# A change to a kernel

A Trainium2 kernel in raw Bass. Each change is traced through the code before it is run; then its result is given, and at the end why.

## The inputs

From the reference program:

~~~python
kernel_name = 'mk_vit_tower_cls_d1_tok_img256_r4_d1f86f'
~~~

The reference program's inputs, by name, type and shape:

~~~text
x: float32 [64, 64, 64, 1]
cls_tok: float32 [1, 1, 64]
L0_tok_p_w: float32 [3, 32]
L0_tok_p_b: float32 [32]
L0_tok_fw1: float32 [4, 32, 32, 12, 12, 2]
L0_tok_fw2: float32 [4, 32, 32, 12, 12, 2]
L0_tok_w_w: float32 [4, 32, 32]
L0_tok_w_b: float32 [4, 32]
L0_tok_bn_g: float32 [4, 32]
L0_tok_bn_b: float32 [4, 32]
L0_tok_q_w: float32 [32, 1]
L0_tok_q_b: float32 [1]
L0_attn_kln_weight: float32 [8, 1, 8]
L0_attn_kln_bias: float32 [8, 1, 8]
L0_attn_vln_weight: float32 [8, 1, 8]
L0_attn_vln_bias: float32 [8, 1, 8]
L0_ffn_router_w: float32 [8, 64]
L0_ffn_w1: float32 [8, 64, 64]
L0_ffn_b1: float32 [8, 64]
L0_ffn_w2: float32 [8, 64, 64]
L0_ffn_b2: float32 [8, 64]
~~~

## The kernel

This version passes the check below. Parts that the changes do not touch are left out, as marked.

~~~python
import numpy as np
import concourse.bass as bass
from concourse import mybir
from contextlib import ExitStack
BATCH, SIDE, CHANNELS, LAYERS = 64, 64, 32, 4
KX_HALF, KY = 12, 12
KX = 2 * KX_HALF
KYH = KY // 2
POSITIONS = SIDE * SIDE
SAMPLES = BATCH * POSITIONS
QUAD = 4
QUADS = BATCH // QUAD
FEATURE_ROWS = 3
FEATURED = 28
PASSES = LAYERS - 1
# ... lines 16 to 18 left out
DIM = HEADS * HEAD_DIM
EXPERTS = 8
TOKENS = SIDE + 1
LN_EPS = 1e-5
SLOTS = BATCH // 2 + 1
# ... lines 24 to 65 left out
def shape_tables():
# ... lines 67 to 71 left out
    average = (p[:, None] % 32 == p[None, :] % 32).astype(np.float32) / QUAD
# ... lines 73 to 77 left out
    sign = np.zeros((128, 1), np.float32)
    sign[0:32], sign[32:64] = 0.5, -0.5
    real = (p < 32).astype(np.float32)[:, None]
    lone = np.where(p < 64, -0.25, 0.0).astype(np.float32)[:, None]
# ... lines 82 to 88 left out
def tower_kernel(nc, images, p_rows, p_cols, mode_w, conv_w, conv_t, layer_cols, q_cols, cls_tok, head_rows,
# ... lines 90 to 96 left out
    AX = mybir.AxisListType
    dram = lambda name, shape: nc.dram_tensor(name, shape, fp32, kind="Internal").ap()
    maps_d = dram("maps", [PASSES, QUADS, 128, POSITIONS])
    half_d = dram("half_inverse", [2, QUADS, KY, 4, 16, QUAD * CHANNELS])
# ... lines 101 to 104 left out
    with ctx:
        def sem(name):
            return ctx.enter_context(nc.semaphore(name))
        def sems(name, n=2):
            return [sem(f"{name}{i}") for i in range(n)]
# ... lines 110 to 113 left out
        arena = ctx.enter_context(nc.sbuf_tensor("arena", [128, ARENA], fp32))
        ps = ctx.enter_context(nc.psum_tensor("ps", [128, 8, 512], fp32))
        view = lambda at, n: arena[:, at:at + n]
        A_MODES = 0
        A_RING = A_MODES + BATCH * KY * KX_HALF
        A_OUT = A_RING + HELD * 768
        A_P = A_OUT + 2 * POSITIONS
        A_G = A_P + POSITIONS
# ... lines 122 to 155 left out
        def take(n):
            top[0] += n
            return view(top[0] - n, n)
# ... lines 159 to 166 left out
        ident, average, image_of = masks[:, 0:128], masks[:, 128:256], masks[:, 256:288]
        head_mask, falling, split_rows = masks[:, 288:352], masks[:, 352:360], masks[:, 360:392]
        sign, real, ones, line = masks[:, 392:393], masks[:, 393:394], masks[:, 394:395], masks[:, 395:459]
        lone = masks[:, 459:460]
# ... lines 171 to 173 left out
        lcols = [take(3) for _ in range(LAYERS)]
        qcols = take(2)
        p0, prow = take(32), take(32)
        pcol = take(4)
# ... lines 178 to 185 stand in the diff
        first_row, junk_row = take(64), take(64)
        cols2, pair_sums = take(2), take(2)
        (x2_sum, m_sum, w01, zero_sum, r1, r2, r3, mean, var, root, inv, t2, t4, qp, q4, qbias, eps_col,
         skip_sum, square_sum, unused, f1, f2, f3, f4) = (take(1) for _ in range(24))
        scale = [take(1) for _ in range(LAYERS)]
        shift = [take(1) for _ in range(LAYERS)]
        placed = take(124)
        expconv = take(FEATURED * CHANNELS)
        mode_q = take(32)
# ... lines 195 to 200 stand in the diff
        layer_in = sem("layer_in")
        tables_in, late_in, zeroed, grids_in = sem("tables_in"), sem("late_in"), sem("zeroed"), sem("grids_in")
# ... lines 203 to 206 left out
        spread_full_0, spread_ev_0 = sem("first_full"), sems("first_ev")
        first_st = sem("first_st")
        feats_zero, f_in = sem("feats_zero"), sems("f_in", FEATS)
        modes_st, last_st, late_st = sems("modes_st"), sem("last_st"), sem("late_st")
        w_in, signed = sems("w_in", KY), sem("signed")
        mix_full, mix_ev, mix_sq = sem("mix_full"), sem("mix_ev"), sem("mix_sq")
        x2_full, x2_ev = sem("x2_full"), sem("x2_ev")
        kx_turned, pads_zero = sem("kx_turned"), sem("pads_zero")
        ix_full, ix_ev, ix_st = sem("ix_full"), sems("ix_ev"), sems("ix_st", 4)
        cols_ready, cols_full, var_ready, root_ready = (sem("cols_ready"), sem("cols_full"), sem("var_ready"),
# ... lines 217 to 223 stand in the diff
        clipped, sums_zero = sem("clipped"), sem("sums_zero")
        h_turned, y_full, y_turned = sem("h_turned"), sem("y_full"), sem("y_turned")
# ... lines 226 to 230 left out
        kl_in, xl_full, xl_ev, xl_st, gl_in = sem("kl_in"), sem("xl_full"), sem("xl_ev"), sem("xl_st"), sems("gl_in")
        stream_in, fin_full = sems("stream_in", 7), sem("fin_full")
        bank_full, bank_ev, line_st = sem("bank_full"), sem("bank_ev"), sems("line_st")
# ... lines 234 to 284 left out
        stored = sem("stored")
# ... lines 286 to 296 left out
        LOGITS = 6
# ... lines 298 to 596 left out
        def vector_chain(dve, links):
            def link(ins):
                links[0] += 1
                ins.then_inc(vchain, 1)
                dve.wait_ge(vchain, links[0])
# ... lines 602 to 720 left out
            for p in range(EXPERTS // 2):
                for j, (at, n) in enumerate(SPREAD):
# ... lines 723 to 725 left out
                    src = ps[:, b:b + 2, :].rearrange("p b n -> p (b n)")[:, 0:n]
# ... lines 727 to 738 left out
        UP = (*range(QUADS),)
        DOWN = (14, 15, 12, 13, 8, 9, 10, 11, 4, 5, 6, 7, 0, 1, 2, 3)
        BACK = (2, 3, 0, 1, 12, 13, 14, 15, 8, 9, 10, 11, 4, 5, 6, 7)
        ORDER = (UP, DOWN, BACK)
# ... lines 743 to 754 left out
        def mixed(l, p):
            return bounce(l)[:, 2048 * (p % 2):2048 * (p % 2) + 2048]
        def kxin(l, p):
            return bounce(l)[:, 4096 + 2048 * (p % 2):6144 + 2048 * (p % 2)]
        SETS = {}
        order = []
        for q in range(QUADS + 1):
            for h in range(2):
                if q < QUADS:
                    order.append(("out", q, h))
                if q:
                    order.append(("next", q - 1, h))
# ... lines 767 to 769 left out
        def set_of(l, kind, q, h):
            return PER_PASS * l + SETS[kind, q, h]
# ... lines 772 to 778 stand in the diff
        def group_of(l, n):
# ... lines 780 to 787 stand in the diff
            steps = []
            for u in range(KY):
                for turn in range(2):
# ... lines 791 to 807 stand in the diff
        def skip_bank(l, u):
            return 6 if u == 1 or (l == PASSES and u % 2) else 4
        def half_stored(l, p):
            return 64 * (KYH // 2 * l + p // 2)
        def staged(l, batch):
            return (256 * (2 * l + 2), (512 + 16 * POOLS) * l + 256)[batch % 2]
        def per_map(l):
            return 128 if l < PASSES - 1 else 32
        def stores(l, n):
            return sum(MOVED * per_map(i) for i in range(l)) + n * per_map(l)
        def loads(l, n):
# ... lines 819 to 827 stand in the diff
            shared = batch == LAST and a > 0
            n = 0
            for t in range(2):
                for j in range(2):
                    for r in range(2):
                        for m in range(2):
# ... lines 834 to 837 left out
                            src = stage[batch % 2][64 * t + 32 * j:64 * t + 32 * j + 32, q % 4:q % 4 + n_quads]\
                                .rearrange("p q (s a n) -> p (q s) a n", s=2, n=72)[:, :, 2 * r + m, :]
                            dst = modes_run[64 * m + 32 * r:64 * m + 32 * r + 32, 4 * q:4 * (q + n_quads), t]\
                                .rearrange("p (q j) n -> p j q n", j=2)[:, j]
                            eng.dma_start(dst, src).then_inc((modes_st[batch % 2], last_st, late_st)[part], 16)
        def last_tile(eng, t):
            for r in range(4):
                eng.dma_start(g_last[64 * t + r:64 * t + 4 * KY:4], line_d[:, t, r]).then_inc(gl_in[t], 16)
        def spectra_placed(eng, l):
            if l == 0:
                eng.wait_ge(modes_st[0], 256)
                eng.wait_ge(first_st, 256)
            else:
                for s in range(2):
                    eng.wait_ge(modes_st[s], (256 * (1 + 2 * l), (512 + 16 * POOLS) * l)[s])
                eng.wait_ge(last_st, 16 * SPS * l)
                eng.wait_ge(late_st, 16 * ACTS * l)
        block = ctx.enter_context(nc.Block())
        @block.sync
        def _(sp):
            for dst, src in ((img[0:BATCH, :], images), (fy.rearrange("p h n -> p (h n)"), fy_d), (fx, fx_d),
                             (masks, masks_d), (p0, p_rows[0:1, :].broadcast_to([128, 32]))):
                sp.dma_start(dst, src).then_inc(tables_in, 16)
# ... lines 861 to 863 left out
            for row in (BATCH, 96):
                sp.dma_start(img[row:row + FEATURE_ROWS, :], grids_d).then_inc(grids_in, 16)
# ... lines 866 to 877 left out
            for j in range(QUAD):
                for r in range(2):
                    for m in range(2):
                        at = 144 * (2 * r + m)
# ... lines 882 to 896 stand in the diff
                    blocks = dst.rearrange("(g c) (j n) -> j c g n", g=4, j=QUAD)
                    for j in range(QUAD):
                        src = half(h_out(l, i), h)[32 * j:32 * j + 32].rearrange("c (g n) -> c g n", g=4)
                        sp.dma_start(blocks[j], src).then_inc(map_st[i % 2], 16)
                else:
                    sp.dma_start(dst, half(h_out(l, i), h)).then_inc(map_st[i % 2], 16)
# ... lines 903 to 905 left out
            def g_load(l, i):
                q = ORDER[l][i]
                for t in range(2):
                    sp.dma_start(gtile[i % 3][64 * t:64 * t + 4 * KY],
                                 half_d[t, q].rearrange("y r g n -> (y r) g n"))\
# ... lines 911 to 928 stand in the diff
                    sp.wait_ge(map_st[s], stores(l, 0))
                for j in range(2):
                    sp.wait_ge(ix_st[2 + j], half_stored(l, KYH - 1) + 64)
                for i in range(QUADS - KEPT):
                    for h in range(2):
                        for pair in range(2):
                            sp.wait_ge(a_free[pair], set_of(l, "out", i, h) + 1)
                        sp.wait_ge(clipped, quad_of(l, i) + 1)
# ... lines 937 to 939 left out
                    if i + 3 < QUADS:
                        g_load(l, i + 3)
            for l in range(PASSES):
                mix(l)
                layer_pass(l)
                sp.wait_ge(xs_ev, 2 * QUADS * (l + 1))
                place_part(sp, l, LAST, 2, 2, 1)
            def stream_load(k):
                sp.dma_start(stream[slot(k)], maps_d[PASSES - 1, CONSUMED[k]]).then_inc(stream_in[slot(k)], 16)
            for s in range(2):
                sp.wait_ge(map_st[s], stores(PASSES, 0))
            for pair in range(2):
                sp.wait_ge(a_full[pair], PER_PASS * PASSES)
            stream_load(2)
            stream_load(3)
            sp.wait_ge(x2_ev, mode_of(LAYERS - 1, 6) + 1)
            stream_load(4)
            sp.wait_ge(x2_full, mode_of(LAYERS - 1, KY - 1) + 1)
# ... lines 958 to 965 left out
            sp.wait_ge(fin_full, QUADS)
# ... lines 967 to 973 left out
        def _(pool):
# ... lines 975 to 984 left out
            for l in range(LAYERS):
                for j in range(QUAD):
                    pool.dma_start(wbd[l][32 * j:32 * j + 32, 32 * j:32 * j + 32], conv_w[l]).then_inc(layer_in, 16)
                if l == 0:
                    for dst, src in ((fyt.rearrange("p h n -> p (h n)"), fyt_d),
                                     (fx2.rearrange("p r n -> p (r n)"), fx2_d), (ix, ix_d), (iy, iy_d),
                                     (qcols, q_cols)):
                        pool.dma_start(dst, src).then_inc(layer_in, 16)
# ... lines 993 to 1001 left out
            for j in range(QUAD):
                for r in range(2):
                    for m in range(2):
                        at = 144 * (2 * r + m)
                        dst = modes_run[64 * m + 32 * r:64 * m + 32 * r + 32, 0:32]\
# ... lines 1007 to 1011 left out
            def place(l, batch):
                parts = ((0, 2), (2, 2)) if batch == LAST else ((0, 4),)
                for a, n_quads in parts:
                    pool.wait_ge(xs_ev, 2 * quad_of(l, 4 * batch + a + n_quads - 1) + 2)
                    if batch == 0:
                        pool.wait_ge(x2_full, mode_of(l, KY - 1) + 1)
                    place_part(pool, l, batch, a, n_quads, 0)
            for l in range(LAYERS):
# ... lines 1020 to 1022 left out
                if l < PASSES:
                    pool.wait_ge(mix_full, mode_of(l, 0) + 1)
                    pool.wait_ge(signed, 2 * (KY * l + HELD))
                    for s in range(2):
                        pads = mixed(l, s).rearrange("p (b x) -> p b x", b=BATCH)[:, :, KX:32]
                        nc.gpsimd.memset(pads, 0.0).then_inc(pads_zero, 1)
# ... lines 1029 to 1034 stand in the diff
                        weights(l + 1, ky)
                    for ky in range(HELD):
                        negate(l + 1, ky)
                    for batch in range(QUADS // 4):
# ... lines 1039 to 1049 left out
            for ri in range(2):
                for m in range(2):
                    row = 32 * ri + 12 * m
# ... lines 1053 to 1066 left out
            pool.wait_ge(fin_full, QUADS)
            nc.gpsimd.memset(cls_pad, 0.0).then_inc(pad_zero, 1)
        @block.scalar
        def _(act):
# ... lines 1071 to 1075 left out
            for h in range(2):
                act.wait_ge(part_full, h + 1)
                for ri in range(2):
                    src = ps[0:64, 2 * h:2 * h + 2, 0:384].rearrange("p b (c n) -> p n b c", c=4)
# ... lines 1080 to 1083 left out
            def spect_part(copy, h):
                src = ps[:, 4 + h, 0:288].rearrange("p (y t a k) -> p t y a k", t=2, a=4, k=KX_HALF)
# ... lines 1086 to 1089 left out
            spect_part(nc.scalar.copy, 0).then_inc(spect_a, 1)
# ... lines 1091 to 1093 left out
            for q in range(0, QUADS, 2):
                act.wait_ge(spread_full_0, q + 1)
                first_evac(nc.scalar.copy, q).then_inc(spread_ev_0[0], 1)
# ... lines 1097 to 1101 left out
            def mix(l):
                for what, n, part in mix_order(l):
                    if what == "half" and part:
                        i = mode_of(l, n)
                        act.wait_ge(mix_full, i + 1)
                        if n >= 4 and l < PASSES:
                            act.wait_ge(x2_ev, i - 3)
                            act.wait_ge(kx_turned, 2 * (KYH * l + n // 2 - 1))
                        src = ps[:, 2 * (n % 2):2 * (n % 2) + 2, 0:384]
                        nc.scalar.copy(mixed_target(l, n), src.rearrange("p m (b k) -> p m b k", b=BATCH))\
                            .then_inc(mix_ev, 1)
                        act.wait_ge(mix_ev, i + 1)
                        nc.scalar.activation(src, src, ACT.Square, accum_out=sums_oo[:, n:n + 1] if n else unused)\
# ... lines 1115 to 1123 stand in the diff
                if q >= 2:
                    act.wait_ge(map_st[q % 2], stores(l, q // 2))
                    act.wait_ge(h_turned, 2 * quad_of(l, q - 2) + 2)
                for pair in range(2 if h else 1):
                    act.wait_ge(a_full[pair], set_of(l, "out", q, h) + 1)
                    nc.scalar.activation(half(h_out(l, q), h)[:, 1024 * pair:1024 * pair + 1024],
                                         ps[:, 2 * pair:2 * pair + 2, :].rearrange("p b n -> p (b n)"), ACT.Relu,
                                         bias=shift[l], scale=scale[l]).then_inc(a_free[pair], 1)
            def square(l, q, h):
                for pair in range(2 if h else 1):
                    act.wait_ge(a_full[pair], set_of(l, "next", q, h) + 1)
                    src = ps[:, 2 * pair:2 * pair + 2, :]
                    i = 4 * q + 2 * h + pair
                    nc.scalar.activation(src, src, ACT.Square, accum_out=sums_x2[:, i:i + 1])\
                        .then_inc(a_free[pair], 1)
# ... lines 1139 to 1187 left out
        def _(pe):
# ... lines 1189 to 1226 left out
            def mode_products(l, u, turn):
                i, s, p, h = mode_of(l, u), u % 2, u // 2, u % 2
                pe.wait_ge(signed, 2 * mode_of(l, 2 * p + 1) + 2)
                if u >= 2:
                    pe.wait_ge(mix_sq, i - 1)
# ... lines 1232 to 1241 left out
                elif i:
                    pe.wait_ge(x2_ev, i - 1 if u in (1, 2) or l == PASSES else i)
# ... lines 1244 to 1247 left out
                                            wbd[l][rows, 64 * m:64 * m + 64], modes[rows, :, e, p, 6 * h:6 * h + 6],
                                            start=True, stop=True)
# ... lines 1250 to 1266 stand in the diff
                                            start=True, stop=True)
# ... lines 1268 to 1274 stand in the diff
                    pe.wait_ge(gam_read, 1)
                else:
                    for s in range(2):
                        pe.wait_ge(a_free[s], PER_PASS * l)
                    pe.wait_ge(xs_ev, 2 * QUADS * l)
                for what, n, part in mix_order(l):
                    if what == "half":
                        mode_products(l, n, part)
                    elif what == "inverse":
                        inverse(l, n)
                    elif what == "sums":
                        sums(l)
# ... lines 1287 to 1294 stand in the diff
                        rows = slice(32 * r, 32 * r + 32)
                        at = 2048 * h + 512 * x
# ... lines 1297 to 1299 left out
            def out_set(l, q, h):
# ... lines 1301 to 1312 left out
                else:
                    u, at = QUAD * q // FEATURED, 128 * (q % (FEATURED // QUAD))
                    pe.wait_ge(conv_exp, 1)
                    pe.wait_ge(f_in[u], 16 * 8)
                    for pair in range(2):
                        free_pair(l, "out", q, h, pair)
                        for g in (2 * pair, 2 * pair + 1):
# ... lines 1320 to 1326 stand in the diff
                        pe.wait_ge(turn_done, 2 * (2 * quad_of(l, q) + h) + i - 1)
                    for n in range(2):
                        for half_x, b in turn:
                            rows = slice(64 * half_x, 64 * half_x + 48)
                            at = 256 * n + 128 * half_x
                            last = nc.tensor.matmul(ps[:, b, at:at + 128], gtile[s][rows, 4 * b + 2 * h + n, :],
                                                    iy[rows, :], start=False, stop=(i >= 2 and n == 1))
                    last.then_inc(a_full[i - 2] if i >= 2 else turn_done, 1)
            def next_set(l, q, h):
                for pair in range(2):
                    free_pair(l, "next", q, h, pair)
                    blocks32(wbd[l + 1], h_out(l, q), h, pair, True).then_inc(a_full[pair], 1)
            def y_transform(l, q, yh):
                n = quad_of(l, q)
                pe.wait_ge(h_turned, 2 * n + 2)
# ... lines 1342 to 1347 stand in the diff
                        here = turned[rows, 2048 * yh:2048 * yh + 2048]
                        src = here.rearrange("p (h g n) -> p g h n", h=2, g=4)[:, x]
                        last = nc.tensor.matmul(ps[32 * x:32 * x + 32, 4 + r, :], fyt[rows, yh, :], src,
                                                start=(yh == 0), stop=(yh == 1))
                if yh:
# ... lines 1353 to 1440 left out
        def _(dve):
            links = [0]
            def link(ins):
                links[0] += 1
                ins.then_inc(vchain, 1)
                dve.wait_ge(vchain, links[0])
            tt, ts, stt = nc.vector.tensor_tensor, nc.vector.tensor_scalar, nc.vector.scalar_tensor_tensor
            ttr = nc.vector.tensor_tensor_reduce
            nc.vector.memset(img[64:128, :], 0.0).then_inc(zeroed, 1)
            nc.vector.memset(prow, 0.0).then_inc(zeroed, 1)
            nc.vector.memset(conv_all, 0.0).then_inc(zeroed, 1)
            nc.vector.memset(prt, 0.0).then_inc(zeroed, 1)
# ... lines 1453 to 1458 stand in the diff
            dve.wait_ge(zeroed, 5)
            nc.vector.transpose(first_map.rearrange("p (h c x) -> p x h c", h=2, x=SIDE),
                                img.rearrange("p (x h y) -> p x h y", h=2, x=SIDE)).then_inc(img_turned, 1)
            exp3 = expand.rearrange("p (b c) -> p b c", c=CHANNELS)
            link(tt(exp3, ident[:, 0:BATCH].unsqueeze(2).broadcast_to([128, BATCH, CHANNELS]),
                    p0.unsqueeze(1).broadcast_to([128, BATCH, CHANNELS]), ALU.mult))
            tt(exp3, exp3, prow.unsqueeze(1).broadcast_to([128, BATCH, CHANNELS]), ALU.add).then_inc(exp_ready, 1)
# ... lines 1466 to 1468 left out
            for h in range(2):
                dve.wait_ge(part_full, h + 1)
                for ri in range(2):
                    src = ps[64:128, 2 * h:2 * h + 2, 0:384].rearrange("p b (c n) -> p n b c", c=4)
# ... lines 1473 to 1479 left out
            src = ps[:, 5, 0:288].rearrange("p (y t a k) -> p t y a k", t=2, a=4, k=KX_HALF)
# ... lines 1481 to 1492 left out
            tt(gam[0:BATCH, 0:1], square_sum[0:BATCH], f2[0:BATCH], ALU.add).then_inc(gam_ready, 1)
# ... lines 1494 to 1528 left out
            def pairs_of(l, u, o):
                own, held = scratch(l)
                link(ttr(out=held[0:64, 0], in0=o[0:64, 0], in1=o[0:64, 1], scale=1.0, scalar=0.0, op0=ALU.mult,
                         op1=ALU.add, accum_out=pair_sums[0:64, u:u + 1]))
            def mode_sums(l, u):
# ... lines 1534 to 1538 left out
                if u == 0:
                    own, held = scratch(l)
# ... lines 1541 to 1546 left out
                for m in range(2):
                    x2 = ps[:, b + m, 0:384].rearrange("p (b k) -> p b k", b=BATCH)
                    last = ttr(out=x2, in0=o[:, m], in1=x2, scale=1.0, scalar=0.0, op0=ALU.mult, op1=ALU.add,
                               accum_out=sums_ox[:, 2 * u + m:2 * u + m + 1])
                last.then_inc(x2_ev, 1)
            def first_sums(l):
                own, held = scratch(l)
                if l:
                    link(ttr(out=by_y, in0=junk_row, in1=junk_row, scale=1.0, scalar=0.0, op0=ALU.mult, op1=ALU.add,
                             accum_out=skip_sum))
# ... lines 1557 to 1560 left out
                link(ttr(out=first_row, in0=junk_row, in1=junk_row, scale=1.0, scalar=0.0, op0=ALU.mult, op1=ALU.add,
                         accum_out=zero_sum))
            def squares_of_first(l):
                own, held = scratch(l)
                pairs_of(l, 0, own)
                link(ttr(out=held, in0=own, in1=own, scale=1.0, scalar=0.0, op0=ALU.mult, op1=ALU.add,
                         accum_out=sums_oo[:, 0:1]))
            def turn_kx(l, p):
                if p == 0:
# ... lines 1570 to 1583 stand in the diff
                    link(stt(out=by_x, in0=moments[:, 1], scalar=256.0, in1=moments[:, 1], op0=ALU.mult, op1=ALU.mult))
# ... lines 1585 to 1612 stand in the diff
                link(stt(out=shift[l], in0=scale[l], scalar=t2, in1=lcols[l][:, 2:3], op0=ALU.mult, op1=ALU.add))
                dve.sem_inc(norm_ready, 1)
            def mix(l):
                for what, n, part in mix_order(l):
                    if what == "half" and part:
# ... lines 1618 to 1635 stand in the diff
                if q >= 2:
                    dve.wait_ge(map_st[q % 2], stores(l, q // 2))
                dst = half(h_out(l, q), 0)[:, 1024:2048]
                dve.wait_ge(a_full[1], set_of(l, "out", q, 0) + 1)
                ts(dst, ps[:, 2:4, :].rearrange("p b n -> p (b n)"), scale[l], shift[l], ALU.mult, ALU.add)\
                    .then_inc(a_free[1], 1)
                dve.wait_ge(a_free[1], set_of(l, "out", q, 0) + 1)
                ts(dst, dst, 0.0, None, ALU.max).then_inc(clipped, 1)
# ... lines 1644 to 1648 left out
            def turn_map(l, q, h):
                n = quad_of(l, q)
                for pair in range(2):
                    dve.wait_ge(a_free[pair], set_of(l, "out", q, h) + 1)
                dve.wait_ge(clipped, n + 1)
                if n:
                    dve.wait_ge(y_full, n)
                if q == 0 and h == 0:
                    for j in range(2):
                        dve.wait_ge(ix_st[2 + j], half_stored(l, KYH - 1) + 64)
                src = half(h_out(l, q), h).rearrange("p (b u y) -> p b u y", u=2, y=32)
                dst = turned.rearrange("p (u h b c) -> p h b u c", u=2, h=2, c=32)[:, h]
                nc.vector.transpose(dst, src).then_inc(h_turned, 1)
            def turn_spectra(l, q):
                n = quad_of(l, q)
# ... lines 1664 to 1669 stand in the diff
                    nc.vector.transpose(dst, src).then_inc(y_turned, 1)
            for l in range(PASSES):
                mix(l)
                for q in range(QUADS + 1):
                    if q < QUADS:
# ... lines 1675 to 1683 left out
            ts(q4, qcols[:, 0:1], 1.0 / QUAD, None, ALU.mult).then_inc(q_ready, 1)
# ... lines 1685 to 1690 left out
            tt(qbias, ps[:, 7, 0:1], qcols[:, 1:2], ALU.add).then_inc(q_read, 1)
            dve.wait_ge(q_read, 2)
            ts(placed[:, 60:64], image_of[:, 0:4], f1, None, ALU.mult).then_inc(z_ready, 1)
# ... lines 1694 to 1722 left out
def kernel(**inputs):
# ... lines 1724 to 1728 left out
    for name in INPUTS:
        array = np.ascontiguousarray(laid[name])
        arrays[f"in_{name}"] = array
        args.append(nc.dram_tensor(f"in_{name}", array.shape, mybir.dt.from_np(array.dtype), kind="ExternalInput").ap())
# ... lines 1733 to 1736 left out
~~~

## The check

Each version is built for the chip and then run in the instruction-level simulator with its race detector on. The run must end, and the outputs must be finite and agree with the reference within bounds. A version can fail by a data race, a semaphore race, a deadlock, NaN or inf, wrong values, a read of memory that it has not written, or a refusal by the build. The simulator fills memory that was never written with NaN and refuses most reads of bytes that still belong to an earlier tile.

## Change 1, to the kernel above

~~~diff
--- before.py
+++ after.py
@@ -178,8 +178,10 @@
         prt = take(128)
         p0c, prc = take(32), take(32)
         sums_x2 = take(64)
-        sums_oo, sums_ox = take(KY), take(2 * KY)
-        weighed = take(KY)
+        energy = take(3 * KY + 2)
+        sums_oo, sums_ox = energy[:, 0:KY], energy[:, KY:3 * KY]
+        lone_energy, other_energy = energy[:, 3 * KY:3 * KY + 1], energy[:, 3 * KY + 1:3 * KY + 2]
+        energy_w, weighed = take(3 * KY + 2), take(3 * KY + 2)
         gam = take(3)
         gam_all = take(6)
         by_x, by_y, junk_x, junk_y = (take(64) for _ in range(4))
@@ -195,6 +197,8 @@
         hrows = take(256)
         stats = take(12 * QUADS)
         gtile = [t.rearrange("p (x n) -> p x n", x=16) for t in (take(2048), *xhalf[0:2])]
+        x_pair = [view(at, 4096).rearrange("p (e n) -> p e n", e=2)
+                  for at in (A_G, A_P, A_G, A_P, A_G + 2048, A_P)]
         SCRATCH = top[0]
         top[0] += 4 * SLOTS + 3 * SLOTS * HEADS
         assert top[0] <= ARENA, top[0]
@@ -217,7 +221,7 @@
                                                         sem("root_ready"))
         norm_ready = sem("norm_ready")
         ld = [sems("ld_a"), sems("ld_b")]
-        g_in = sems("g_in", 3)
+        g_in, g_first = sems("g_in", 3), sem("g_first")
         map_st = sems("map_st")
         turn_done = sem("turn_done")
         a_full, a_free = sems("a_full"), sems("a_free")
@@ -772,7 +776,8 @@
         def quad_of(l, q):
             return QUADS * l + q
         def tile_use(l, q):
-            return 32 * (len(range(q % 3, QUADS, 3)) * l + q // 3 + 1)
+            s = q % 3
+            return 32 * (len(range(s, QUADS, 3)) - (s == 0)) * l + 32 * (q // 3 + (s > 0))
         def mode_of(l, u):
             return KY * l + u
         GROUPED = 4 * KYH
@@ -780,8 +785,14 @@
             return GROUPED * l + n
         def first_half(l):
             return ORDER[l][0] // 8
+        LAST_SIX = ((KYH - 1, 0), (KYH - 1, 1), (KYH - 2, 2), (KYH - 2, 3), (KYH - 1, 2), (KYH - 1, 3))
+        def place_of(n):
+            return divmod(n, 4) if n < GROUPED - 6 else LAST_SIX[n - (GROUPED - 6)]
+        def turn_of(p, r):
+            return GROUPED - 6 + LAST_SIX.index((p, r)) if (p, r) in LAST_SIX else 4 * p + r
         def chunk(l, n):
-            return 2 * ((n // 2 + first_half(l)) % 2) + n % 2
+            r = place_of(n)[1]
+            return 2 * ((r // 2 + first_half(l)) % 2) + r % 2
         AHEAD = 6
         def mix_order(l):
             groups = list(range(GROUPED)) if l < PASSES else []
@@ -791,17 +802,20 @@
                     steps.append(("half", u, turn))
                     if 2 * u + turn >= AHEAD and groups:
                         steps.append(("inverse", groups.pop(0), 0))
-            for n in groups:
-                steps.append(("inverse", n, 0))
-            return steps + [("sums", 0, 0), ("norm", 0, 0)]
+            tail = [("inverse", n, 0) for n in groups]
+            return steps + tail[0:1] + [("sums", 0, 0)] + tail[1:2] + [("root", 0, 0)] + tail[2:3] + [("norm", 0, 0)] + tail[3:]
         LAST_GROUPS = GROUPED - AHEAD
+        LAST_BANKS = (6, 4, 2, 6, 4, 6)
+        LAST_BEFORE = (17, None, None, 18, 19, 21)
+        LAST_BY = (0, 0, 1, 0, 1, 0)
         def inverse_bank(n):
-            return 6 if n < LAST_GROUPS else (6, 0, 2)[(n - LAST_GROUPS) % 3]
+            return 6 if n < LAST_GROUPS else LAST_BANKS[n - LAST_GROUPS]
+        def evac_by(n):
+            return LAST_BY[n - LAST_GROUPS] if n >= LAST_GROUPS else 0 if n % 2 else 1
         def evac_of(l, n):
-            own = LAST_GROUPS // 2
-            if n >= LAST_GROUPS:
-                return 0, (own + AHEAD) * l + own + n - LAST_GROUPS + 1
-            return (0, (own + AHEAD) * l + n // 2 + 1) if n % 2 else (1, own * l + n // 2 + 1)
+            who = evac_by(n)
+            whole = sum(evac_by(i) == who for i in range(GROUPED))
+            return who, whole * l + sum(evac_by(i) == who for i in range(n + 1))
         def wait_group(eng, l, n):
             who, count = evac_of(l, n)
             eng.wait_ge(ix_ev[who], count)
@@ -819,9 +833,29 @@
             return 16 * (MOVED * (l - 1) + n)
         TURNS = (((0, 0), (1, 1)), ((0, 2), (1, 3)), ((0, 1), (1, 0)), ((0, 3), (1, 2)))
         def inverse_evac(copy, l, n):
-            b, c, p = inverse_bank(n), chunk(l, n), n // 4
-            both = view((A_G, A_P)[p % 2], 4096).rearrange("p (e n) -> p e n", e=2)
-            return copy(both[:, :, 512 * c:512 * c + 512], ps[:, b:b + 2, :])
+            b, c, p = inverse_bank(n), chunk(l, n), place_of(n)[0]
+            return copy(x_pair[p][:, :, 512 * c:512 * c + 512], ps[:, b:b + 2, :])
+        def staging_free(eng, l, n):
+            p = place_of(n)[0]
+            eng.wait_ge(ix_st[2 * (p % 2) + chunk(l, n) // 2], half_stored(l, p))
+        def store_inverse(eng, l, p, i):
+            for n in range(2):
+                wait_group(eng, l, turn_of(p, 2 * i + n))
+            j = (i + first_half(l)) % 2
+            both = x_pair[p].rearrange("p e (q n) -> p e q n", n=128)
+            for e in range(2):
+                for t in range(2):
+                    eng.dma_start(half_d[t, 8 * j:8 * j + 8, 2 * p + e].rearrange("q r g n -> (r g) q n"),
+                                  both[64 * t:64 * t + 64, e, 8 * j:8 * j + 8]).then_inc(ix_st[2 * (p % 2) + j], 16)
+        def first_tile(eng, l, p):
+            for n in range(2):
+                wait_group(eng, l, turn_of(p, n))
+            q = ORDER[l][0]
+            for t in range(2):
+                for e in range(2):
+                    row = 64 * t + 4 * (2 * p + e)
+                    eng.dma_start(gtile[0][row:row + 4].rearrange("r g n -> r (g n)").rearrange("r (g n) -> r g n", g=16),
+                                  x_pair[p][64 * t:64 * t + 64, e, 128 * q:128 * q + 128]).then_inc(g_first, 16)
         LAST = QUADS // 4 - 1
         SPS, ACTS, POOLS = 6, 5, 5
         def place_part(eng, l, batch, a, n_quads, part):
@@ -882,15 +916,6 @@
                         dst = modes_run[64 * m + 32 * r:64 * m + 32 * r + 32, 32:64]\
                             .rearrange("p (q j) t n -> p j q (t n)", j=QUAD)[:, j]
                         sp.dma_start(dst, first_stage[1][32 * j:32 * j + 32, :, at:at + 144]).then_inc(first_st, 16)
-            def store_inverse(l, p, i):
-                for n in range(2):
-                    wait_group(sp, l, 4 * p + 2 * i + n)
-                j = (i + first_half(l)) % 2
-                both = view((A_G, A_P)[p % 2], 4096).rearrange("p (e q n) -> p e q n", e=2, n=128)
-                for e in range(2):
-                    for t in range(2):
-                        sp.dma_start(half_d[t, 8 * j:8 * j + 8, 2 * p + e].rearrange("q r g n -> (r g) q n"),
-                                     both[64 * t:64 * t + 64, e, 8 * j:8 * j + 8]).then_inc(ix_st[2 * (p % 2) + j], 16)
             def map_store(l, i, h):
                 dst = maps_d[l, ORDER[l][i], :, 2048 * h:2048 * h + 2048]
                 if l < PASSES - 1:
@@ -911,18 +936,17 @@
                       .then_inc(g_in[i % 3], 16)
             def mix(l):
                 for p in range(KYH - 2):
-                    store_inverse(l, p, 0)
-                    store_inverse(l, p, 1)
-                store_inverse(l, KYH - 2, 0)
-                store_inverse(l, KYH - 1, 0)
-                store_inverse(l, KYH - 2, 1)
+                    store_inverse(sp, l, p, 0)
+                    store_inverse(sp, l, p, 1)
+                store_inverse(sp, l, KYH - 2, 0)
+                store_inverse(sp, l, KYH - 1, 0)
+                store_inverse(sp, l, KYH - 2, 1)
                 j = first_half(l)
                 sp.wait_ge(ix_st[j], half_stored(l, KYH - 2) + 64)
                 sp.wait_ge(ix_st[2 + j], half_stored(l, KYH - 1) + 64)
-                g_load(l, 0)
-                store_inverse(l, KYH - 1, 1)
+                sp.wait_ge(ix_st[1 - j], half_stored(l, KYH - 2))
+                g_load(l, 1)
                 sp.wait_ge(ix_st[1 - j], half_stored(l, KYH - 2) + 64)
-                g_load(l, 1)
                 g_load(l, 2)
             def layer_pass(l):
                 for s in range(2):
@@ -1029,6 +1053,10 @@
                     pool.wait_ge(pads_zero, 2 * l + 2)
                 for ky in range(HELD, KY):
                     negate(l, ky)
+                if l < PASSES:
+                    for p in range(KYH):
+                        first_tile(pool, l, p)
+                    store_inverse(pool, l, KYH - 1, 1)
                 if l + 1 < LAYERS:
                     pool.wait_ge(xs_ev, 2 * quad_of(l, 0) + 2)
                     for ky in range(HELD):
@@ -1115,9 +1143,9 @@
                             .then_inc(mix_sq, 1)
                     elif what == "inverse" and evac_of(l, n)[0] == 0:
                         act.wait_ge(ix_full, group_of(l, n) + 1)
-                        act.wait_ge(ix_st[2 * (n // 4 % 2) + chunk(l, n) // 2], half_stored(l, n // 4))
+                        staging_free(act, l, n)
                         inverse_evac(nc.scalar.copy, l, n).then_inc(ix_ev[0], 1)
-                    elif what == "norm":
+                    elif what == "root":
                         act.wait_ge(var_ready, l + 1)
                         nc.scalar.activation(root, var, ACT.Sqrt, bias=eps_col).then_inc(root_ready, 1)
             def relu(l, q, h):
@@ -1250,17 +1278,19 @@
                 if turn:
                     last.then_inc(x2_full, 1)
             def inverse(l, n):
-                p, b, c = n // 4, inverse_bank(n), chunk(l, n)
+                (p, r), b, c = place_of(n), inverse_bank(n), chunk(l, n)
                 if n % 2 == 0:
-                    pe.wait_ge(kx_turned, 2 * (KYH * l + p) + n % 4 // 2 + 1)
+                    pe.wait_ge(kx_turned, 2 * (KYH * l + p) + r // 2 + 1)
                 if n == 0:
                     pe.wait_ge(x2_ev, mode_of(l, 1) + 1)
-                elif n <= LAST_GROUPS:
+                elif n < LAST_GROUPS:
                     wait_group(pe, l, n - 1)
-                elif n < LAST_GROUPS + 3:
-                    pe.wait_ge(mix_sq, mode_of(l, KY - 2 + n - LAST_GROUPS - 1) + 1)
+                elif n == LAST_GROUPS + 1:
+                    pe.wait_ge(x2_ev, mode_of(l, KY - 1) + 1)
+                elif n == LAST_GROUPS + 2:
+                    pe.wait_ge(mix_sq, mode_of(l, KY - 1) + 1)
                 else:
-                    wait_group(pe, l, n - 3)
+                    wait_group(pe, l, LAST_BEFORE[n - LAST_GROUPS])
                 for e in range(2):
                     rows = slice(64 * e, 64 * e + 64)
                     last = nc.tensor.matmul(ps[:, b + e, :], ix[rows, :], kxin(l, p)[rows, 512 * c:512 * c + 512],
@@ -1268,7 +1298,7 @@
                 last.then_inc(ix_full, 1)
             def sums(l):
                 pe.wait_ge(cols_ready, l + 1)
-                nc.tensor.matmul(ps[:, 4, 0:2], average, cols2, start=True, stop=True).then_inc(cols_full, 1)
+                nc.tensor.matmul(ps[:, 0, 0:2], average, cols2, start=True, stop=True).then_inc(cols_full, 1)
             def mix(l):
                 spectra_placed(pe, l)
                 if l == 0:
@@ -1287,8 +1317,10 @@
             def free_pair(l, kind, q, h, pair):
                 if SETS[kind, q, h]:
                     pe.wait_ge(a_free[pair], set_of(l, kind, q, h))
+                elif pair == 0:
+                    pe.wait_ge(var_ready, l + 1)
                 else:
-                    wait_group(pe, l, GROUPED - 2 + pair)
+                    wait_group(pe, l, LAST_GROUPS + 2)
             def blocks32(w, source, h, pair, last_one):
                 for x in range(4):
                     for r in (2 * pair, 2 * pair + 1):
@@ -1320,7 +1352,9 @@
                             rows = slice(32 * g, 32 * g + 32)
                             nc.tensor.matmul(ps[:, g, :], expconv[rows, at:at + 128],
                                              feats[u][rows, 512 * h:512 * h + 512], start=True, stop=False)
-                if h == 0:
+                if h == 0 and q == 0:
+                    pe.wait_ge(g_first, 16 * 4 * KYH * (l + 1))
+                elif h == 0:
                     pe.wait_ge(g_in[s], tile_use(l, q))
                 for i, turn in enumerate(TURNS):
                     if i >= 2:
@@ -1342,6 +1376,9 @@
                 if n:
                     pe.wait_ge(xs_ev, 2 * n)
                     pe.wait_ge(y_turned, 2 * n)
+                if q == 0 and yh == 0:
+                    for g in (GROUPED - 2, GROUPED - 1):
+                        wait_group(pe, l, g)
                 for x in range(4):
                     for r in range(4):
                         rows = slice(32 * r, 32 * r + 32)
@@ -1453,6 +1490,10 @@
             nc.vector.memset(eps_col, BN_EPS).then_inc(zeroed, 1)
             link(nc.vector.memset(placed, 0.0))
             link(nc.vector.memset(pair_sums, 0.0))
+            link(nc.vector.memset(energy_w[:, 0:KY], 2.0 / POSITIONS))
+            link(nc.vector.memset(energy_w[:, KY:3 * KY], 4.0 / POSITIONS))
+            link(nc.vector.memset(energy_w[:, 3 * KY:3 * KY + 1], 2.0 / POSITIONS))
+            link(nc.vector.memset(energy_w[:, 3 * KY + 1:3 * KY + 2], 1.0))
             nc.vector.memset(sums_x2, 0.0).then_inc(sums_zero, 1)
             dve.wait_ge(tables_in, 16 * 9)
             dve.wait_ge(grids_in, 48)
@@ -1570,14 +1611,15 @@
                     dve.wait_ge(pads_zero, 2 * l + 2)
                 if p >= 2:
                     dve.wait_ge(ix_full, group_of(l, 4 * (p - 1)))
-                for i in range(2):
-                    j = (i + first_half(l)) % 2
-                    src = mixed(l, p).rearrange("p (b x) -> p b x", b=BATCH)[:, 32 * j:32 * j + 32]
-                    dst = kxin(l, p)[:, 1024 * j:1024 * j + 1024].rearrange("p (b o) -> p b o", o=32)
-                    nc.vector.transpose(dst, src).then_inc(kx_turned, 1)
-            def norm_sums(l):
-                dve.wait_ge(mix_sq, mode_of(l, KY - 1) + 1)
-                dve.wait_ge(x2_ev, mode_of(l, KY - 1) + 1)
+                turn_half(l, p, 0)
+                turn_half(l, p, 1)
+            def turn_half(l, p, i):
+                j = (i + first_half(l)) % 2
+                src = mixed(l, p).rearrange("p (b x) -> p b x", b=BATCH)[:, 32 * j:32 * j + 32]
+                dst = kxin(l, p)[:, 1024 * j:1024 * j + 1024].rearrange("p (b o) -> p b o", o=32)
+                nc.vector.transpose(dst, src).then_inc(kx_turned, 1)
+            def early_sums(l):
+                dve.wait_ge(mix_sq, mode_of(l, 1) + 1)
                 if l:
                     moments = stats.rearrange("p (n k) -> p k n", k=3)
                     link(nc.vector.reduce_sum(f1, sums_x2, AX.X))
@@ -1585,28 +1627,30 @@
                     link(ttr(out=junk_x, in0=by_x, in1=moments[:, 2], scale=1.0, scalar=0.0, op0=ALU.add, op1=ALU.add,
                              accum_out=f2))
                     link(tt(x2_sum, f1, f2, ALU.add))
-                link(nc.vector.reduce_sum(weighed, sums_ox.rearrange("p (u m) -> p u m", m=2), AX.X))
-                link(stt(out=weighed, in0=weighed, scalar=2.0, in1=sums_oo, op0=ALU.mult, op1=ALU.add))
-                link(nc.vector.reduce_sum(r1, weighed, AX.X))
-                link(nc.vector.reduce_sum(w01, weighed[:, 0:2], AX.X))
+                link(nc.vector.reduce_sum(r1, sums_ox[:, 0:4], AX.X))
                 link(nc.vector.reduce_sum(r2, sums_oo[:, 0:2], AX.X))
+                link(stt(out=w01, in0=r1, scalar=2.0, in1=r2, op0=ALU.mult, op1=ALU.add))
                 link(stt(out=r3, in0=w01, scalar=2.0, in1=r2, op0=ALU.mult, op1=ALU.add))
-                link(stt(out=r2, in0=r3, scalar=lone, in1=r1, op0=ALU.mult, op1=ALU.add))
                 link(nc.vector.reduce_sum(r1, pair_sums, AX.X))
-                link(stt(out=r2, in0=r1, scalar=sign, in1=r2, op0=ALU.mult, op1=ALU.add))
+                link(tt(r2, r1, sign, ALU.mult))
+                link(stt(out=lone_energy, in0=r3, scalar=lone, in1=r2, op0=ALU.mult, op1=ALU.add))
                 if l:
                     link(tt(r3, zero_sum, skip_sum, ALU.subtract))
                 link(tt(r1, r3 if l else zero_sum, real, ALU.mult))
-                link(stt(out=r3, in0=r1, scalar=1.0 / POSITIONS, in1=x2_sum, op0=ALU.mult, op1=ALU.add))
-                stt(out=cols2[:, 0:1], in0=r2, scalar=2.0 / POSITIONS, in1=r3, op0=ALU.mult, op1=ALU.add)\
-                    .then_inc(cols_ready, 1)
-            def norm(l):
+                link(stt(out=other_energy, in0=r1, scalar=1.0 / POSITIONS, in1=x2_sum, op0=ALU.mult, op1=ALU.add))
+            def norm_sums(l):
+                dve.wait_ge(mix_sq, mode_of(l, KY - 1) + 1)
+                dve.wait_ge(x2_ev, mode_of(l, KY - 1) + 1)
+                ttr(out=weighed, in0=energy, in1=energy_w, scale=1.0, scalar=0.0, op0=ALU.mult, op1=ALU.add,
+                    accum_out=cols2[:, 0:1]).then_inc(cols_ready, 1)
+            def spread_of(l):
                 dve.wait_ge(cols_full, l + 1)
-                link(ts(mean, ps[:, 4, 1:2], float(QUAD) / SAMPLES, None, ALU.mult))
-                link(ts(t2, ps[:, 4, 0:1], float(QUAD) / SAMPLES, None, ALU.mult))
+                link(ts(mean, ps[:, 0, 1:2], float(QUAD) / SAMPLES, None, ALU.mult))
+                link(ts(t2, ps[:, 0, 0:1], float(QUAD) / SAMPLES, None, ALU.mult))
                 ts(var, t2, 0.0, None, ALU.max).then_inc(var_ready, 1)
                 link(tt(t4, mean, lcols[l][:, 0:1], ALU.add))
                 link(tt(t2, lcols[l][:, 0:1], t4, ALU.subtract))
+            def norm(l):
                 dve.wait_ge(root_ready, l + 1)
                 link(nc.vector.reciprocal(inv, root))
                 link(tt(scale[l], inv, lcols[l][:, 1:2], ALU.mult))
@@ -1618,18 +1662,27 @@
                         mode_sums(l, n)
                         if n == 1:
                             pairs_of(l, 1, of_mode(l, 1))
-                        if n % 2 and l < PASSES:
+                        if n == KY - 1:
+                            if l < PASSES:
+                                dve.wait_ge(ix_full, group_of(l, 4 * (KYH - 2)))
+                                turn_half(l, KYH - 1, 0)
+                            norm_sums(l)
+                            if l < PASSES:
+                                turn_half(l, KYH - 1, 1)
+                        elif n % 2 and l < PASSES:
                             turn_kx(l, n // 2)
                         if n == 2:
                             first_sums(l)
                         if n == 4:
                             squares_of_first(l)
+                        if n == 6:
+                            early_sums(l)
                     elif what == "inverse" and evac_of(l, n)[0] == 1:
                         dve.wait_ge(ix_full, group_of(l, n) + 1)
-                        dve.wait_ge(ix_st[2 * (n // 4 % 2) + chunk(l, n) // 2], half_stored(l, n // 4))
+                        staging_free(dve, l, n)
                         inverse_evac(nc.vector.tensor_copy, l, n).then_inc(ix_ev[1], 1)
-                    elif what == "sums":
-                        norm_sums(l)
+                    elif what == "root":
+                        spread_of(l)
                     elif what == "norm":
                         norm(l)
             def relu(l, q):
@@ -1664,6 +1717,9 @@
                 dve.wait_ge(y_full, n + 1)
                 if n:
                     dve.wait_ge(xs_full, 2 * n)
+                if q == 0:
+                    for j in range(2):
+                        dve.wait_ge(ix_st[j], half_stored(l, KYH - 2) + 64)
                 for e in range(2):
                     src = ps[:, 4 + e:8:2, :].rearrange("p s (x c) -> p c x s", c=32)
                     dst = spectra.rearrange("p (k e c) -> p e c k", e=2, c=32)[:, e]
~~~

### Trace

**Step 1. The diff, hunk by hunk.**
- Columns: `energy` (38 columns) holds `sums_oo`, `sums_ox` and two extra columns. `energy_w` and `weighed` have 38 each.
- `x_pair`: six staging views. p = 4 moves to `A_G + 2048`.
- `g_first` is a new semaphore. `tile_use` is recounted.
- `LAST_SIX`, `place_of`, `turn_of`, `chunk`: the last six inverse groups are reordered.
- `mix_order`: "sums", "root" and "norm" go between the tail groups. `LAST_BANKS`, `LAST_BEFORE` and `LAST_BY` set banks, waits and evacuating engine.
- `staging_free`, `store_inverse` and `first_tile` become shared helpers. `first_tile` copies SBUF to SBUF into `gtile[0]`.
- SP `mix`: `g_load(l, 0)` is gone and `g_load(l, 1)` comes earlier. Pool gains six `first_tile` calls and the last store.
- ACT: `staging_free`, "root". PE: new waits in `inverse`, `sums` in bank 0, and changes to `free_pair`, `out_set`, `y_transform`.
- DVE: memsets of `energy_w`, `turn_half`, `early_sums`, `norm_sums`, `spread_of`, and a wait in `turn_spectra`.

**Step 2. Group order and banks.** KYH = 6 and GROUPED = 24. Halves with 2u+turn from 6 to 23 pop groups 0 to 17, leaving a tail of 18 to 23. Their places are (5,0), (5,1), (4,2), (4,3), (5,2), (5,3).
- 18, bank 6: waits for group 17's evacuation.
- 19, bank 4: waits `x2_ev` of mode 11, the last user of skip bank 4.
- 20, bank 2: waits `mix_sq` of mode 11, whose products are in banks 2 and 3.
- 21, 22 and 23 wait on 18, 19 and 21, the earlier users of banks 6, 4 and 6.

All predecessors match.

**Step 3. Evacuation counts.** ACT has the odd groups under 18 (9) plus 18, 19, 21, 23: 13 per layer. DVE has 9 plus 20 and 22: 11. `evac_of` sums exactly these, in each engine's program order.

**Step 4. Can the tail deadlock?** DVE at half 11 waits `ix_full` for groups 0 to 15. Group 15 is issued after half (10,1), so PE reaches it first. `turn_half(5, 0)` raises `kx_turned` to 11 and lets group 18 run, then `norm_sums` gives `cols_ready`. Group 22 needs 12, given right after `norm_sums`. PE takes 18, sums, 19, 20 with no cycle. `root` needs `var_ready`, issued in `spread_of` before `norm`, while ACT has evacuated 18 and 19. No cycle appears.

**Step 5. Bank 0.** `sums` writes `ps[:, 0, 0:2]` after `cols_ready`, which follows `mix_sq` of mode 11 and so of mode 10. `free_pair` for pair 0 waits `var_ready`. Both PSUM reads are linked before `var`, so this holds. Pair 1 waits group 20, the last user of banks 2 and 3. `y_transform` waits groups 22 and 23 for banks 4 to 7; 23 in turn followed 21.

**Step 6. Statistics.** The old value was (2/POSITIONS)·(2·ox + oo + lone part + sign part) + rest. The weights 2/P for 12 columns, 4/P for 24, 2/P for one and 1 for one give the same sum. `early_sums` runs at n = 6, after `first_sums` (n = 2), `pairs_of(l, 1)` (n = 1) and `squares_of_first` (n = 4), so its inputs exist. The four memsets cover all 38 columns of `energy_w`.

**Step 7. `g_first` and `g_in` counts.** `first_tile` issues 4 DMAs per p, 24 per layer. `16 * 4 * KYH * (l + 1)` = 384 at l = 0, the full total. Slot 0 now gets 5 loads per layer. For q = 3, l = 0, `tile_use` = 32, one load of two DMAs. For q = 1 it is also 32. These agree.

**Step 8. The moved staging of p = 4.** It takes `A_G+2048` to `A_G+6144`. Its e = 0 part covers the e = 1 part of p = 2 column for column, and `ix_st[chunk // 2] >= 64 * (3l + 2)` covers p = 2's SP stores. `turn_spectra` now waits p = 4's stores. The layout of `xhalf` and `spectra` is in left-out lines, so their exact overlap is not judged.

**Step 9. Who protects the source of `first_tile`?** The Pool DMA reads `x_pair[p][64 * t:..., e, 128 * q:128 * q + 128]`. At l = 0, p = 0, q = `ORDER[0][0]` = 0, this is columns 0 to 127 of each e at `A_G`. `x_pair[2]` is the same `A_G`. Group 8 has `place_of` (2, 0) and `chunk` = 0, so DVE's `inverse_evac` writes columns 0 to 511, covering those read bytes.

DVE waits before that write on `ix_full` ≥ 9 and on `staging_free`, which is only `eng.wait_ge(ix_st[...], half_stored(l, p))` = `ix_st[0]` ≥ 64. For p = 0, `ix_st[0]` is raised by `store_inverse(sp, ...)` alone. The Pool copy raises `g_first`. Since `g_first` is a new name, every use is in the diff: the declaration, `first_tile` and the wait in `out_set`. That last wait is on PE after the whole mix, far past group 8.

**Step 10. Does another chain order it?** Pool issues `first_tile(pool, l, 0)` only after `negate(l, ky)` for ky up to 11. Group 8 follows half (7,0), whose product needs `signed` only through mode 7. So the copy of p = 0 may not even be issued when group 8 is evacuated. If issued, DVE waits on nothing that shows its completion: the Trainium skill's DMA page says nothing orders DMAs across the 16 engines and that the ordering available is the completion semaphore. SP's stores reaching 64 therefore say nothing about Pool's copy. The same gap exists for p = 1 against p = 3 at `A_P`, p = 3 against p = 5, and p = 2's e = 1 bytes against p = 4.

**Step 11. Remaining places.** The write into `gtile[0]` follows groups of this layer, and PE began the layer after the previous one's sets, so that side is ordered. In `turn_map`, the overwrite of `A_P` follows `a_free` of the first set, hence `g_first`. In `first_tile` the destination has shape [4, 16, 128] and the source [64, 128]. Element counts agree at 8192 and rows run along dim 0, but whether the builder accepts unequal shapes is not stated in the Trainium skill, so this does not carry the verdict.

**Step 12. Weighing.** Banks, counts, statistics and the tail order close. The staging reuse has a reader, Pool's `first_tile` DMA, that no writer waits for, and it appears in layer 0 at group 8. If the copy is late enough, the values would also be wrong, but the unordered accesses come first. The forecast is a data race on the SBUF staging between Pool's copy and the evacuation two p later.

Verdict before the run: it fails with a data race (chance of passing: 7 in 100).

### Result

The version failed with a data race.

~~~text
RaceCondition: Single-core race (core 0)
WRITE(arena) without proper synchronization with prior op READ(arena) that updates g_first to 16, but this WRITE only waited on g_first >= 0. The prior op is SDMA packets on SWDGE queue 0 (qPoolDynamic) engines 0,1,2,3 (#58 on engine 0).
Prior Instruction I-1166 :  PL DMACopy wait:S[ix_ev0]>=1 out=[dt.float32@arena_set+41433:[[44840, 4], [128, 16], [1, 128]]] in=[dt.float32@arena_set+26112:[[44840, 64], [1, 1], [1, 128]]] queue=qPoolDynamic mode=Copy oob_is_err=True cce_op=AluOpType.bypass single_packet=False ant_dge_precooked=False  update:S[g_first]+=16
Current Instruction I-14168 : DVE TensorCopy wait:S[ix_st0]>=64 out=[dt.float32@arena_set+26112:[[44840, 128], [2048, 2], [1, 512]]] in=[dt.float32@ps_set+3072:[[4096, 128], [1, 1024]]]  update:S[ix_ev1]++1
~~~

## Trying a fix

Step 9 found it: I-1166 is `first_tile` at p = 0, and I-14168 is DVE's group 8 evacuation, which waits only `ix_st0` >= 64. Likely the same slip: `g_load(l, 2)` over p = 4. Parity semaphores let writers count copies without mixing those in flight.

~~~diff
--- before.py
+++ after.py
@@ -222,5 +222,5 @@
         norm_ready = sem("norm_ready")
         ld = [sems("ld_a"), sems("ld_b")]
-        g_in, g_first = sems("g_in", 3), sem("g_first")
+        g_in, g_first = sems("g_in", 3), sems("g_first")
         map_st = sems("map_st")
         turn_done = sem("turn_done")
@@ -839,4 +839,5 @@
             p = place_of(n)[0]
             eng.wait_ge(ix_st[2 * (p % 2) + chunk(l, n) // 2], half_stored(l, p))
+            eng.wait_ge(g_first[p % 2], half_stored(l, p))
         def store_inverse(eng, l, p, i):
             for n in range(2):
@@ -856,5 +857,5 @@
                     row = 64 * t + 4 * (2 * p + e)
                     eng.dma_start(gtile[0][row:row + 4].rearrange("r g n -> r (g n)").rearrange("r (g n) -> r g n", g=16),
-                                  x_pair[p][64 * t:64 * t + 64, e, 128 * q:128 * q + 128]).then_inc(g_first, 16)
+                                  x_pair[p][64 * t:64 * t + 64, e, 128 * q:128 * q + 128]).then_inc(g_first[p % 2], 16)
         LAST = QUADS // 4 - 1
         SPS, ACTS, POOLS = 6, 5, 5
@@ -948,4 +949,5 @@
                 g_load(l, 1)
                 sp.wait_ge(ix_st[1 - j], half_stored(l, KYH - 2) + 64)
+                sp.wait_ge(g_first[0], half_stored(l, KYH - 2) + 64)
                 g_load(l, 2)
             def layer_pass(l):
@@ -1354,5 +1356,6 @@
                                              feats[u][rows, 512 * h:512 * h + 512], start=True, stop=False)
                 if h == 0 and q == 0:
-                    pe.wait_ge(g_first, 16 * 4 * KYH * (l + 1))
+                    for copied in g_first:
+                        pe.wait_ge(copied, 16 * 2 * KYH * (l + 1))
                 elif h == 0:
                     pe.wait_ge(g_in[s], tile_use(l, q))
~~~

Each p adds 64 to its parity's semaphore, so `half_stored` counts both kinds of reader, and PE's total becomes 192 per layer and parity. A copy follows an evacuation that waited for its predecessor, which keeps the counts ordered. Group 8 now depends on Pool finishing its negations; a deadlock there would need left-out weight loads to wait on later modes. One added semaphore and hidden overlaps of the moved staging remain risks; passing is likelier than not. Chance of passing: 73 in 100.

The patched version stopped with an error in the simulator.

~~~text
RuntimeError: Attempt to update semaphore #158 ix_st3 in software dma but it must start at 0 and instead its value is 128
~~~

### A second try, on top of the first

The reported race is gone; the run got past it to a fault that it hid. A software DMA updates `ix_st3`, which stands at 128 where the simulator requires 0. At l = 0 `first_half` is 0, so SP's second-half stores of p = 1 and p = 3 each add 4 * 16 = 64 to `ix_st[3]`, giving 128. The change's `store_inverse(pool, l, KYH - 1, 1)` then increments it from Pool. A repair must keep the two kinds of DMA on separate semaphores. A Pool semaphore would split the `half_stored` counts, whose second half alternates with `first_half`, at every waiter. Returning this one store to SP, after `g_load(l, 2)`, keeps all counts; the six `first_tile` copies stay on Pool, whose `g_first` pair no other queue raises.

~~~diff
--- before.py
+++ after.py
@@ -951,4 +951,5 @@
                 sp.wait_ge(g_first[0], half_stored(l, KYH - 2) + 64)
                 g_load(l, 2)
+                store_inverse(sp, l, KYH - 1, 1)
             def layer_pass(l):
                 for s in range(2):
@@ -1059,5 +1060,4 @@
                     for p in range(KYH):
                         first_tile(pool, l, p)
-                    store_inverse(pool, l, KYH - 1, 1)
                 if l + 1 < LAYERS:
                     pool.wait_ge(xs_ev, 2 * quad_of(l, 0) + 2)
~~~

Every `ix_st` increment now comes from SP, and each total is unchanged. The three tile loads precede the store and read only the first half, so none needs it; groups 22 and 23 do not depend on SP's later work, so no cycle arises. The store precedes `layer_pass`, whose waits need it. What remains is later code the run may not have reached: the moved staging of p = 4, later layers and the reordered sums. Chance of passing: 72 in 100.

The patched version passed the check.

The pass confirms that both reported faults are gone; the patch cures them, though it was not run on a chip. It gives up Pool's last store. The wait before `g_load(l, 2)` guesses at `xhalf` and had no run alone. Corrections: group 8 also waits `ix_full`; "at every waiter": `turn_spectra` waits `ix_st[j]`, even p; "three tile loads": two; "six `first_tile` copies": six calls of four DMAs.

## Why change 1 failed

Before the change only SP's stores read the staging, and the `ix_st` waits covered them. The Trainium skill's DMA page decides the first fault: nothing orders DMAs across engines, and the completion semaphore is the ordering available. So here each later writer has to be ordered after the new reader's completion, by its own wait or by one that it follows. A chip is exposed too: a late copy would put p = 2 spectra into `gtile[0]`.

The second fault goes against that page's advice to dedicate a DMA semaphore, and breaks the rule that the message states: a semaphore that a software DMA updates must start at 0. The change had moved one store to Pool while leaving it on a semaphore that SP's DMAs had already raised; before it, SP issued all stores of `ix_st`.

The trace in hindsight. The forecast was right, by the real cause. Steps 9 and 10 decided it, and they hold. The message's access patterns, 4×16×128 out and 64×1×128 in, settle step 11's doubt: the copy's unequal shapes were built. Step 8 left `xhalf` open, and step 11 took the place of `turned` as `A_P` from left-out lines.

The trace missed a second fault: SP and Pool both raise one `ix_st`. The first try's run stopped on it once the race was gone. Nor did the trace raise that SP's tile loads likely write over staging that `first_tile` still reads. In the patched version the wait of p = 4's evacuations orders `g_load(l, 1)` after p = 2's copies, and a `g_first[0]` wait stands before `g_load(l, 2)`; this place was not run as a fault of its own.

To carry over. When a change adds a second reader, on another queue with its own semaphore, to a reused staging buffer, look at every later writer of those bytes for a wait on that semaphore, its own or one that it follows; the old reader's semaphore does not cover it. When it moves a DMA to Pool's software queue, check that the semaphore it raises is not already raised by another queue.
